# A change to a kernel

A Trainium2 kernel in raw Bass. Each change is traced through the code before it is run; then its result is given, and at the end why.

## The inputs

From the reference program:

~~~python
kernel_name = 'mk_gnn_resnorm_d1_gnn_r8_97a9ef'
~~~

The reference program's inputs, by name, type and shape:

~~~text
x: float32 [6250, 128]
src: int32 [206250]
dst: int32 [206250]
edge_type_6: int32 [206250]
node_type_3: int32 [6250]
L0_gnn_Wk: float32 [2, 3, 128, 128]
L0_gnn_Wq: float32 [2, 3, 128, 128]
L0_gnn_Wv: float32 [2, 3, 128, 128]
L0_gnn_Wa: float32 [2, 3, 128, 128]
L0_gnn_pri: float32 [2, 8, 6]
L0_gnn_Watt: float32 [2, 8, 6, 16, 16]
L0_gnn_Wmsg: float32 [2, 8, 6, 16, 16]
L0_gnn_skip: float32 [2, 3]
~~~

## The kernel

This version passes the check below. Parts that the changes do not touch are left out, as marked.

~~~python
from contextlib import ExitStack
import concourse.bass as bass
from concourse import mybir
ALU = mybir.AluOpType
ACT = mybir.ActivationFunctionType
F32 = mybir.dt.float32
BF16 = mybir.dt.bfloat16
I32 = mybir.dt.int32
X_AXIS = mybir.AxisListType.X
P = 128
N, D, H = 6250, 128, 8
HD = D // H
NT, ET, L = 3, 6, 2
E = 206250
EPS = 1e-5
BIG = 2.0 ** 100
TE = P
CT = P // H
QT = 4
# ... lines 20 to 22 left out
NG = -(-TILES // P)
# ... lines 24 to 26 left out
NPAD = 6400
NB = 256
NBLK = NPAD // NB
XT = -(-N // P)
XR = N - (XT - 1) * P
ROW = 2 * D
# ... lines 33 to 47 left out
class Chunk:
    def __init__(self, l, turn, k):
        self.l, self.turn, self.k = l, turn, k
        self.c = turn * 6 + k
        self.par, self.tri = k % 2, k % 3
        self.all = l * NCH + self.c
        self.use = l * -(-(NCH - self.par) // 2) + (turn * 3 + k // 2)
        self.use3 = l * -(-(NCH - self.tri) // 3) + (turn * 2 + k // 3)
    def quarters(self, q):
        return self.all * NQ + (q + 1)
    def before(self, n):
        if isinstance(self.turn, int) and self.c < n:
            return None
        return Chunk(self.l, self.turn, self.k - n)
def wait(eng, sem, value):
    if not (isinstance(value, int) and value <= 0):
        eng.wait_ge(sem, value)
def over_chunks(eng, l, body):
    def step(turn, k):
        chunks = [Chunk(l, turn, n) for n in (k, k - 1, k - 2, k + 1)]
        if isinstance(turn, int):
# ... lines 69 to 74 left out
    with eng.Fori(0, turns) as turn:
        for k in range(6):
            step(turn, peeled + k)
    for c in range(peeled + 6 * turns, NCH + 2):
        step(0, c)
def hgt_kernel(nc, x, src, dst, etype, ntype, Wk, Wq, Wv, Wa, pri, Watt, Wmsg, skip, out):
    table = nc.dram_tensor("kv_table", [NPAD * ET, ROW], F32).ap()
    queries = nc.dram_tensor("queries", [NPAD, D], F32).ap()
# ... lines 83 to 86 left out
    with ExitStack() as kept:
        def sb(name, shape, dt=F32, ctx=kept):
            return ctx.enter_context(nc.sbuf_tensor(name, shape, dt))
        def sem(name):
            return kept.enter_context(nc.semaphore(name))
        banks = [kept.enter_context(nc.psum_tensor(f"bank{i}", [P, 512], F32)) for i in range(8)]
        x_t = sb("x_t", [P, NPAD])
        acc = sb("acc", [P, NPAD])
        ntype_b = sb("ntype_b", [P, NPAD], BF16)
        windows = sb("windows", [1, TILES], I32)
        edge_ix = sb("edge_ix", [P, NCH, 2 * CT], I32)
        ident = sb("ident", [P, P])
        ramp = sb("ramp", [P, TE])
        tile_sel = sb("tile_sel", [P, CT])
        head_sel = sb("head_sel", [P, H])
        head_rep = sb("head_rep", [H, P])
        head_exp = sb("head_exp", [H, P])
        head_sum = sb("head_sum", [P, 2 * P - H])
        lane = sb("lane", [P, 1])
        prepare(nc, sb, sem, banks, x, src, dst, etype, ntype, x_t, ntype_b, edge_ix, windows, ident,
                ramp, tile_sel, head_sel, head_rep, head_exp, head_sum, lane, dst_pad, places, edge_masks,
                tile_masks)
        node_sems = {n: sem(n) for n in (
            "w_in", "bd_zero", "bd_scaled", "masked", "tables_kv", "kvq_done", "kv_sb", "q_sb", "tables_mm", "evac_act",
            "evac_dve", "query_out", "acc_zero")}
# ... lines 112 to 119 stand in the diff
                  head_rep, head_exp, head_sum, lane, table, queries, places, edge_masks, tile_masks)
            node_out(nc, l, out_sems, banks, x_t, acc, ntype_b, ident, Wa, skip, x, out)
def prepare(nc, sb, sem, banks, x, src, dst, etype, ntype, x_t, ntype_b, edge_ix, windows, ident, ramp,
            tile_sel, head_sel, head_rep, head_exp, head_sum, lane, dst_pad, places, edge_masks, tile_masks):
    with ExitStack() as ctx:
        dst_i = sb("dst_i", [P, NG, TE], I32, ctx)
        src_i = sb("src_i", [P, NG, TE], I32, ctx)
        et_i = sb("et_i", [P, NG, TE], I32, ctx)
        dst_f = sb("dst_f", [P, NG, TE], F32, ctx)
        row_f = sb("row_f", [P, NG, TE], F32, ctx)
        rel_f = sb("rel_f", [P, NG, TE], F32, ctx)
        rel_h = sb("rel_h", [P, NG, TE], BF16, ctx)
        ntype_i = sb("ntype_i", [P, N], I32, ctx)
        masks = sb("masks", [P, NG, M_W], BF16, ctx)
        x_in = sb("x_in", [P, XT, D], F32, ctx)
# ... lines 135 to 139 left out
        filled = sem("filled")
        edges_in = sem("edges_in")
        x_loaded = sem("x_loaded")
        ntype_in = sem("ntype_in")
        dst_padded = sem("dst_padded")
        ends_in = sem("ends_in")
        windows_in = sem("windows_in")
        ident_step = sem("ident_step")
        consts = sem("consts")
        prep = sem("prep")
        turned = sem("turned")
        put = sem("put")
        rows_made = sem("rows_made")
        masks_out = sem("masks_out")
        sels = sem("sels")
        places_made = sem("places_made")
        def tiles_view(a, g0, g1):
            return a[g0 * P * TE:g1 * P * TE].rearrange("(g p e) -> p g e", p=P, e=TE)
        with nc.Block() as block:
            @block.sync
            def _(sp):
                sp.dma_start(x_in[:, 0:XT - 1, :], x[0:(XT - 1) * P, :].rearrange("(b p) f -> p b f", p=P)).then_inc(x_loaded, 16)
                sp.dma_start(x_in[0:XR, XT - 1, :], x[(XT - 1) * P:N, :]).then_inc(x_loaded, 16)
# ... lines 163 to 168 left out
                sp.dma_start(ntype_i[:, :], ntype.rearrange("(a n) -> a n", a=1).to_broadcast([P, N])).then_inc(ntype_in, 16)
# ... lines 170 to 173 left out
                with nc.allow_non_contiguous_dma(reason="one node of each tile, once"):
# ... lines 175 to 189 left out
            @block.gpsimd
            def _(pool):
                pool.memset(dst_i[:, :, :], N).then_inc(filled, 1)
# ... lines 193 to 195 left out
                pool.memset(ident[:, :], 0.0).then_inc(ident_step, 1)
# ... lines 197 to 202 left out
                pool.affine_select(out=ident[:, :], in_=ident[:, :], compare_op=ALU.not_equal, fill=1.0,
# ... lines 204 to 220 left out
                pool.memset(x_t[:, N:NPAD], 0.0).then_inc(consts, 1)
                pool.memset(ntype_b[:, N:NPAD], 0.0).then_inc(consts, 1)
            @block.vector
            def _(dve):
                v = nc.vector
                dve.wait_ge(consts, 1)
                v.tensor_reduce(tile_sel[:, :], ident[:, :].rearrange("p (t h) -> p t h", h=H), X_AXIS, ALU.add).then_inc(sels, 1)
                v.tensor_reduce(head_sel[:, :], ident[:, :].rearrange("p (t h) -> p h t", h=H), X_AXIS, ALU.add).then_inc(sels, 1)
                dve.wait_ge(edges_in, 16 * 9)
                v.tensor_copy(dst_f[:, :, :], dst_i[:, :, :]).then_inc(prep, 1)
                v.scalar_tensor_tensor(row_f[:, :, :], src_i[:, :, :], float(ET), et_i[:, :, :], ALU.mult, ALU.add).then_inc(prep, 1)
                dve.wait_ge(prep, 1)
                first = dst_f[:, :, 0:1].to_broadcast([P, NG, TE])
                last = dst_f[:, :, TE - 1:TE].to_broadcast([P, NG, TE])
                d = dst_f[:, :, :]
                v.tensor_tensor(rel_f[:, :, :], d, first, ALU.subtract).then_inc(prep, 1)
# ... lines 237 to 239 left out
                v.tensor_copy(ntype_b[:, 0:N], ntype_i[:, :]).then_inc(places_made, 1)
# ... lines 241 to 243 left out
                v.tensor_tensor(masks[:, :, M_AM + 1:M_AM + TE], dst_f[:, :, 1:TE], dst_f[:, :, 0:TE - 1], ALU.is_equal).then_inc(prep, 1)
                v.tensor_tensor(masks[:, :, M_CM:M_CM + TE], d, first, ALU.is_equal).then_inc(prep, 1)
                v.tensor_tensor(masks[:, :, M_DM:M_DM + TE], d, last, ALU.is_equal).then_inc(prep, 1)
                dve.wait_ge(prep, 9)
                for k, (to, of, n) in enumerate(((M_A + 1, M_AM + 1, TE - 1), (M_C, M_CM, TE), (M_D, M_DM, TE))):
                    v.tensor_scalar(masks[:, :, to:to + n], masks[:, :, of:of + n], 1.0, BIG, ALU.subtract, ALU.mult).then_inc(prep, 2)
                dve.wait_ge(ends_in, 48)
                v.memset(rowm[:, :], 0.0).then_inc(rows_made, 1)
                v.tensor_tensor(goes_on[:, :], first_i[:, :], last_i[:, 0:CT], ALU.is_equal).then_inc(rows_made, 1)
                v.tensor_tensor(whole[:, :], first_i[:, :], last_i[:, 1:CT + 1], ALU.is_equal).then_inc(rows_made, 1)
                dve.wait_ge(rows_made, 3)
                f = R_W // 2
                v.tensor_tensor(rowm[:, f + R_A:f + R_A + CT], goes_on[:, :], whole[:, :], ALU.mult).then_inc(rows_made, 1)
                v.tensor_copy(rowm[:, f + R_C:f + R_C + CT], goes_on[:, :]).then_inc(rows_made, 1)
                v.tensor_copy(rowm[:, f + R_CR:f + R_CR + CT - 1], goes_on[:, 1:CT]).then_inc(rows_made, 1)
                v.tensor_tensor(rowm[:, f + R_AR:f + R_AR + CT - 1], goes_on[:, 1:CT], whole[:, 1:CT], ALU.mult).then_inc(rows_made, 1)
                dve.wait_ge(rows_made, 7)
                v.tensor_scalar(rowm[:, 0:f], rowm[:, f:2 * f], 1.0, BIG, ALU.subtract, ALU.mult).then_inc(rows_made, 2)
            @block.tensor
            def _(pe):
                pe.wait_ge(consts, 1)
                pe.wait_ge(x_loaded, 32)
                for g in range(NT_GROUPS):
                    if g >= 2:
                        pe.wait_ge(put, g - 1)
                    for k, b in enumerate(range(g * 4, min(g * 4 + 4, XT))):
                        n = P if b < XT - 1 else XR
                        last = nc.tensor.transpose(banks[g % 2][:, k * P:k * P + n], x_in[0:n, b, :], ident[0:n, 0:n])
                    last.then_inc(turned, 1)
                pe.wait_ge(prep, 3)
                for g in range(NG):
                    pe.wait_ge(put, NT_GROUPS + g - 1)
                    n = P if g < NG - 1 else GL
                    bank = banks[(NT_GROUPS + g) % 2]
                    nc.tensor.transpose(bank[:, 0:n], row_f[0:n, g, :], ident[0:n, 0:n])
                    nc.tensor.transpose(bank[:, P:P + n], rel_f[0:n, g, :], ident[0:n, 0:n]).then_inc(turned, 1)
            @block.scalar
            def _(act):
                a = nc.scalar
                for g in range(NT_GROUPS):
                    act.wait_ge(turned, g + 1)
                    n = min(N, (g + 1) * 4 * P) - g * 4 * P
                    a.activation(x_t[:, g * 4 * P:g * 4 * P + n], banks[g % 2][:, 0:n], ACT.Copy).then_inc(put, 1)
                for g in range(NG):
                    act.wait_ge(turned, NT_GROUPS + g + 1)
                    n = P if g < NG - 1 else GL
                    c0, c1 = g * P // CT, (g * P + n) // CT
                    bank = banks[(NT_GROUPS + g) % 2]
                    a.activation(edge_ix[:, c0:c1, 0:CT], bank[:, 0:n].rearrange("p (c t) -> p c t", t=CT), ACT.Copy)
                    a.activation(edge_ix[:, c0:c1, CT:2 * CT].bitcast(F32), bank[:, P:P + n].rearrange("p (c t) -> p c t", t=CT), ACT.Copy).then_inc(put, 1)
NT_GROUPS = -(-XT // 4)
def tables(nc, l, s, banks, x_t, acc, ntype_b, Wk, Wq, Wv, pri, Watt, Wmsg, table, queries):
    HALF = ET // 2 * D
    with ExitStack() as ctx:
        def sb(name, shape, dt=F32):
            return ctx.enter_context(nc.sbuf_tensor(f"tab_{name}_{l}", shape, dt))
# ... lines 300 to 302 left out
        masked = sb("masked", [P, NT, NB])
        kv_t = sb("kv_t", [P, 2, NB])
        q_rows = sb("q_rows", [P, 2, D])
        rows = sb("rows", [P, 2, ET, 2, D])
# ... lines 307 to 310 left out
        with nc.Block() as block:
            @block.sync
            def _(sp):
                for w, a in ((wk, Wk), (wv, Wv), (wq, Wq)):
                    sp.dma_start(w[:, :, :], a[l].rearrange("t k n -> k t n")).then_inc(s["w_in"], 16)
                with nc.allow_non_contiguous_dma(reason="48 values"):
                    sp.dma_start(prior[:, :], pri[l].rearrange("h (a t) -> h a t", a=1).to_broadcast([H, HD, ET])).then_inc(s["w_in"], 16)
                sp.wait_ge(s["bd_zero"], l + 1)
                for i, a in ((0, Watt), (1, Wmsg)):
                    for h in range(H):
                        r = slice(h * HD, (h + 1) * HD)
                        sp.dma_start(bd[r, i, :, r], a[l, h].rearrange("t d o -> d t o")).then_inc(s["w_in"], 16)
                with sp.Fori(0, NBLK) as b:
                    for i in range(2):
                        if i == 0:
                            sp.wait_ge(s["q_sb"], (blocks(b) + 1))
                            sp.dma_start(queries[bass.ds(b * NB, NB), :].rearrange("(i p) f -> p i f", p=P), q_rows[:, :, :]).then_inc(s["query_out"], 16)
                        sp.wait_ge(s["evac_act"], blocks(b) * 4 + 2 * (i + 1))
                        sp.wait_ge(s["evac_dve"], blocks(b) * 4 + 2 * (i + 1))
                        sp.dma_start(table[bass.ds(b * (NB * ET) + i * (P * ET), P * ET), :].rearrange("(p t) f -> p (t f)", t=ET),
                                     rows[:, i, :, :, :].rearrange("p t k f -> p (t k f)")).then_inc(s["table_out"][i], 16)
                sp.wait_ge(s["query_out"], (l + 1) * NBLK * 16)
                for i in range(2):
                    sp.wait_ge(s["table_out"][i], (l + 1) * NBLK * 16)
            @block.gpsimd
            def _(pool):
                pool.memset(bd[:, :, :, :], 0.0).then_inc(s["bd_zero"], 1)
                pool.memset(acc[:, :], 0.0).then_inc(s["acc_zero"], 1)
            @block.vector
            def _(dve):
                v = nc.vector
                def mask(b):
                    for t in range(NT):
                        v.scalar_tensor_tensor(masked[:, t, :], ntype_b[:, bass.ds(b * NB, NB)], float(t), x_t[:, bass.ds(b * NB, NB)],
                                               ALU.is_equal, ALU.mult).then_inc(s["masked"], 1)
# ... lines 346 to 356 left out
                def block_of(b, more, reuse):
                    if more:
                        dve.wait_ge(s["kvq_done"], (blocks(b) + 1))
                        mask(b + 1)
                    for i in evac(b):
                        if reuse:
                            dve.wait_ge(s["table_out"][i], (blocks(b) * 16))
# ... lines 364 to 368 left out
            def _(pe):
                t_ = nc.tensor
                pe.wait_ge(s["w_in"], 16 * loads * (l + 1))
                pe.wait_ge(s["bd_scaled"], l + 1)
                def block_of(b, reuse):
                    pe.wait_ge(s["masked"], (blocks(b) + 1) * NT)
                    if reuse:
                        pe.wait_ge(s["q_sb"], blocks(b))
                        pe.wait_ge(s["kv_sb"], blocks(b))
                    for i, w in enumerate((wk, wv)):
                        for t in range(NT):
                            last = t_.matmul(kv_ps[:, i * NB:(i + 1) * NB], w[:, t, :], masked[:, t, :], start=(t == 0), stop=(t == NT - 1))
                    last.then_inc(s["tables_kv"], 1)
                    for i in range(2):
                        for t in range(NT):
                            last = t_.matmul(q_ps[:, i * D:(i + 1) * D], masked[:, t, i * P:(i + 1) * P], wq[:, t, :], start=(t == 0), stop=(t == NT - 1))
                    last.then_inc(s["kvq_done"], 1)
                    pe.wait_ge(s["kv_sb"], (blocks(b) + 1))
                    for i in range(2):
                        for kv in range(2):
                            for hf in range(2):
                                if i == 1:
                                    pe.wait_ge(s["evac_dve" if kv else "evac_act"], blocks(b) * 4 + (hf + 1))
                                elif reuse:
                                    pe.wait_ge(s["evac_dve" if kv else "evac_act"], blocks(b) * 4 - 2 + (hf + 1))
                                t_.matmul(tab_ps[2 * kv + hf][:, 0:HALF], kv_t[:, kv, i * P:(i + 1) * P],
                                          bd[:, kv, 3 * hf:3 * hf + 3, :].rearrange("p t f -> p (t f)"), start=True, stop=True).then_inc(s["tables_mm"], 1)
                block_of(0, l > 0)
                with pe.Fori(1, NBLK) as b:
                    block_of(b, True)
            @block.scalar
            def _(act):
                a = nc.scalar
                def block_of(b, reuse):
                    act.wait_ge(s["tables_kv"], (blocks(b) + 1))
                    if reuse:
                        act.wait_ge(s["tables_mm"], blocks(b) * 8)
                    a.activation(kv_t[:, :, :], kv_ps[:, :].rearrange("p (k n) -> p k n", k=2), ACT.Copy).then_inc(s["kv_sb"], 1)
                    act.wait_ge(s["kvq_done"], (blocks(b) + 1))
                    if reuse:
                        act.wait_ge(s["query_out"], (blocks(b) * 16))
                    a.activation(q_rows[:, :, :], q_ps[:, 0:2 * D].rearrange("p (i f) -> p i f", i=2), ACT.Copy).then_inc(s["q_sb"], 1)
                    for i in range(2):
                        for hf in range(2):
                            act.wait_ge(s["tables_mm"], blocks(b) * 8 + (i * 4 + hf + 1))
                            if hf == 0 and reuse:
                                act.wait_ge(s["table_out"][i], (blocks(b) * 16))
                            a.activation(rows[:, i, 3 * hf:3 * hf + 3, 0, :], tab_ps[hf][:, 0:HALF].rearrange("p (t f) -> p t f", f=D), ACT.Copy).then_inc(s["evac_act"], 1)
                block_of(0, l > 0)
                with act.Fori(1, NBLK) as b:
                    block_of(b, True)
# ... lines 420 to 429 left out
def edges(nc, l, s, banks, acc, edge_ix, windows, ident, ramp, tile_sel, head_sel, head_rep, head_exp,
          head_sum, lane, table, queries, places, edge_masks, tile_masks):
    with ExitStack() as ctx:
        def sb(name, shape, dt=F32):
            return ctx.enter_context(nc.sbuf_tensor(f"edge_{name}_{l}", shape, dt))
# ... lines 435 to 476 left out
        with nc.Block() as block:
            @block.sync
            def _(sp):
                regs = [sp.alloc_register(f"sp_window_{l}_{k}") for k in range(QT)]
                def body(ch, prev, older, nxt):
                    if ch is None:
                        return
                    p, was = ch.par, ch.before(2)
                    if was:
                        sp.wait_ge(s["spread_made"], was.quarters(NQ - 1))
                    sp.dma_start(pl[p][:, :], places[bass.ds(ch.c * CT, CT), :].rearrange("(a t) e -> a (t e)", a=1).to_broadcast([P, CT * TE])).then_inc(s["places_in"][p], 16)
                    for q in range(NQ):
                        if was:
                            sp.wait_ge(s["q_spread"], was.quarters(q))
                        sp.load(regs, windows[0:1, bass.ds(ch.c * CT + q * QT, QT)])
                        for k in range(QT):
                            w = sp.snap(regs[k], min_val=0, max_val=N)
                            sp.dma_start(qw[p][:, q * QT + k, :], queries[bass.ds(w, TE), :]).then_inc(s["queries_in"][p][q], 16)
                    if was:
                        sp.wait_ge(s["stat_steps"], stat(was, STEPS[-1]))
                    sp.dma_start(em[p][:, :], edge_masks[bass.ds(ch.c * CT, CT), :].rearrange("t (a m) -> t a m", a=1).to_broadcast([CT, H, M_W])).then_inc(s["masks_in"][p], 16)
                    sp.dma_start(tm[p][:, :], tile_masks[bass.ds(ch.c, 1), :].to_broadcast([H, R_W])).then_inc(s["masks_in"][p], 16)
                over_chunks(sp, l, body)
            @block.gpsimd
            def _(pool):
# ... lines 502 to 525 left out
            def _(act):
                a = nc.scalar
                def build(ch, q):
# ... lines 529 to 533 left out
                    for k in range(QT):
                        j = q * QT + k
                        last = a.activation(dist[q % 2][:, k, :], ramp[:, :], ACT.Abs, bias=rel[:, j:j + 1], scale=-1.0)
# ... lines 537 to 591 left out
            def _(pe):
                t_ = nc.tensor
                def spread_queries(ch, q, first):
# ... lines 595 to 598 left out
                    for k in range(QT):
                        last = t_.matmul(qe_ps[q % 2][:, k * TE:(k + 1) * TE], qw[ch.par][:, q * QT + k, :], spread[q % 2][:, k, :], start=True, stop=True)
                    last.then_inc(s["q_spread"], 1)
                def turn_keys(ch, q, first):
# ... lines 603 to 605 left out
                    for k in range(QT):
                        last = t_.transpose(kt_ps[q % 2][:, k * TE:(k + 1) * TE], kv[ch.tri][:, q * QT + k, 0:D], ident[:, :])
                    last.then_inc(s["keys_t"], 1)
                def sum_heads(ch, q):
                    pe.wait_ge(s["products"], ch.quarters(q))
                    for k in range(QT):
                        j = q * QT + k
                        last = t_.matmul(scores_t(ch), head_sum[:, P - H - H * j:2 * P - H - H * j], prod[q % 2][:, k * TE:(k + 1) * TE],
                                         start=(j == 0), stop=(j == CT - 1))
                    last.then_inc(s["scores"], 1)
                def sum_messages(ch, q, first):
# ... lines 617 to 621 left out
                    for k in range(QT):
                        last = t_.matmul(ag_ps[q % 2][:, k * TE:(k + 1) * TE], msg[:, q * QT + k, :], onehot[ch.par][:, q * QT + k, :], start=True, stop=True)
# ... lines 624 to 630 left out
                def body(ch, prev, older, nxt):
# ... lines 632 to 664 left out
                    if prev:
                        pe.wait_ge(s["stat_steps"], stat(prev, "weights"))
                        t_.transpose(wts_ps(prev), wave["wts"][:, :], ident[:, :]).then_inc(s["pe_steps"], 1)
                        pe.wait_ge(s["stat_steps"], stat(prev, "acc_factor"))
                        pe.wait_ge(s["act_steps"], act_stat(prev, "weights_sb"))
                        t_.matmul(factor_ps(prev), head_exp[:, :], factor[:, :], start=True, stop=True).then_inc(s["pe_steps"], 1)
# ... lines 671 to 678 left out
            @block.vector
            def _(dve):
                v = nc.vector
                regs = [dve.alloc_register(f"dve_window_{l}_{k}") for k in range(CT + 1)]
                for i in range(2):
                    v.memset(state[i][:, 0:1], -BIG if i == 0 else 0.0).then_inc(s["carry_init"], 1)
                def product(ch, q):
                    dve.wait_ge(s["keys_t"], ch.quarters(q))
                    dve.wait_ge(s["q_spread_sb"], ch.quarters(q))
                    wait(dve, s["scores"], ch.quarters(q) - 2)
                    v.tensor_tensor(prod[q % 2][:, :], kt_ps[q % 2][:, :], qe[q % 2][:, :], ALU.mult).then_inc(s["products"], 1)
                def message(ch, q):
                    w = wts_e[:, q * QT * H:(q + 1) * QT * H].rearrange("p (k h) -> p k h", h=H).unsqueeze(3).to_broadcast([P, QT, H, HD])
                    was = ch.quarters(q) - NQ
                    wait(dve, s["summed"], was)
                    v.tensor_tensor(msg[:, q * QT:(q + 1) * QT, :].rearrange("p k (h d) -> p k h d", h=H),
                                    kv[ch.tri][:, q * QT:(q + 1) * QT, D:2 * D].rearrange("p k (h d) -> p k h d", h=H), w, ALU.mult).then_inc(s["messages"], 1)
                def add(ch, j, at):
# ... lines 697 to 700 left out
                    v.tensor_tensor(acc[:, bass.ds(at[j], TE)], acc[:, bass.ds(at[j], TE)], ag_ps[q % 2][:, k * TE:(k + 1) * TE], ALU.add).then_inc(s["added"], 1)
                def adds(ch):
                    at = [dve.snap(r, min_val=0, max_val=N) for r in regs[0:CT]]
                    for j in range(CT):
                        yield add(ch, j, at)
                def carried(ch):
                    w = dve.snap(regs[CT], min_val=0, max_val=N)
# ... lines 708 to 710 left out
                    v.tensor_tensor(acc[:, bass.ds(w, 1)], acc[:, bass.ds(w, 1)], factor_ps(ch), ALU.mult).then_inc(s["added"], 1)
                def stats(ch, more):
# ... lines 713 to 725 left out
                    v.tensor_tensor_scan(W["fwd"][:, :], fwd_a, scores_t(ch), -BIG, ALU.add, ALU.max).then_inc(s["stat_steps"], 1)
                    own("run_max_fwd")
                    v.tensor_tensor_scan(rev(W["run"]), rev(m, TE, M_A + 1), rev(W["fwd"]), -BIG, ALU.add, ALU.max).then_inc(s["stat_steps"], 1)
                    own("run_max")
                    v.tensor_tensor(ends[0][:, :, :], W["run"][:, 0:TE:TE - 1].unsqueeze(2).to_broadcast([P, 2, CT]),
                                    tile_sel[:, :].unsqueeze(1).to_broadcast([P, 2, CT]), ALU.mult).then_inc(s["stat_steps"], 1)
                    yield
                    dve.wait_ge(s["pe_steps"], pe_stat(ch, "max_rows"))
                    v.tensor_tensor_scan(state[0][:, 1:CT + 1], t[:, R_A:R_A + CT], rows_ps(ch, 0)[:, CT:2 * CT], state[0][:, 0:1], ALU.add, ALU.max).then_inc(s["stat_steps"], 1)
                    own("max_carry")
                    v.tensor_tensor(sides[0][:, 0, :], state[0][:, 0:CT], t[:, R_C:R_C + CT], ALU.add).then_inc(s["stat_steps"], 1)
                    v.tensor_tensor(right[0][:, :], t[:, R_CR:R_CR + CT], rows_ps(ch, 0)[:, 1:CT + 1], ALU.add).then_inc(s["stat_steps"], 1)
# ... lines 738 to 740 left out
                    v.tensor_tensor_scan(rev(sides[0][:, 1, :], CT), rev(t, CT, R_AR), rev(right[0], CT), -BIG, ALU.add, ALU.max).then_inc(s["stat_steps"], 1)
# ... lines 742 to 744 left out
                    v.tensor_tensor(picked[0][:, :, :], cols_ps(ch, 0).rearrange("p (a t) -> p a t", a=2), tile_sel[:, :].unsqueeze(1).to_broadcast([P, 2, CT]), ALU.mult).then_inc(s["stat_steps"], 1)
                    own("max_pick")
                    v.tensor_reduce(cols[0][:, :], picked[0][:, :, :], X_AXIS, ALU.add).then_inc(s["stat_steps"], 1)
                    own("max_picked")
                    v.scalar_tensor_tensor(W["first"][:, :], m[:, M_C:M_C + TE], cols[0][:, 0:1], W["run"][:, :], ALU.add, ALU.max).then_inc(s["stat_steps"], 1)
                    own("max_first")
                    v.scalar_tensor_tensor(W["all"][:, :], m[:, M_D:M_D + TE], cols[0][:, 1:2], W["first"][:, :], ALU.add, ALU.max).then_inc(s["stat_steps"], 1)
                    own("max_all")
                    v.tensor_tensor(W["shift"][:, :], scores_t(ch), W["all"][:, :], ALU.subtract).then_inc(s["stat_steps"], 1)
                    v.tensor_tensor(alpha_arg[:, :], cols[0][0:H, 0:1], W["all"][0:H, 0:1], ALU.subtract).then_inc(s["stat_steps"], 1)
                    yield
                    dve.wait_ge(s["act_steps"], act_stat(ch, "exps"))
                    v.tensor_tensor_scan(W["fwd"][:, :], m[:, M_AM:M_AM + TE], W["ea"][:, :], 0.0, ALU.mult, ALU.add).then_inc(s["stat_steps"], 1)
                    own("run_sum_fwd")
                    v.tensor_tensor_scan(rev(W["run"]), rev(m, TE, M_A + 1), rev(W["fwd"]), 0.0, ALU.add, ALU.max).then_inc(s["stat_steps"], 1)
                    own("run_sum")
                    v.tensor_tensor(ends[1][:, :, :], W["run"][:, 0:TE:TE - 1].unsqueeze(2).to_broadcast([P, 2, CT]),
                                    tile_sel[:, :].unsqueeze(1).to_broadcast([P, 2, CT]), ALU.mult).then_inc(s["stat_steps"], 1)
                    v.tensor_tensor(state[1][:, 0:1], state[1][:, 0:1], alpha[:, :], ALU.mult).then_inc(s["stat_steps"], 1)
# ... lines 764 to 766 left out
                    v.tensor_tensor_scan(state[1][:, 1:CT + 1], t[:, f + R_A:f + R_A + CT], rows_ps(ch, 1)[:, CT:2 * CT], state[1][:, 0:1], ALU.mult, ALU.add).then_inc(s["stat_steps"], 1)
                    own("sum_carry")
                    v.tensor_tensor(sides[1][:, 0, :], state[1][:, 0:CT], t[:, f + R_C:f + R_C + CT], ALU.mult).then_inc(s["stat_steps"], 1)
                    v.tensor_tensor(right[1][:, :], t[:, f + R_CR:f + R_CR + CT], rows_ps(ch, 1)[:, 1:CT + 1], ALU.mult).then_inc(s["stat_steps"], 1)
                    own("sum_right_in")
                    v.tensor_tensor(right[1][:, :], right[1][:, :], state[1][:, 1:CT + 1], ALU.add).then_inc(s["stat_steps"], 1)
                    own("sum_right_top")
                    v.tensor_tensor_scan(rev(sides[1][:, 1, :], CT), rev(t, CT, f + R_AR), rev(right[1], CT), 0.0, ALU.mult, ALU.max).then_inc(s["stat_steps"], 1)
                    yield
                    dve.wait_ge(s["pe_steps"], pe_stat(ch, "sum_cols"))
                    v.tensor_tensor(picked[1][:, :, :], cols_ps(ch, 1).rearrange("p (a t) -> p a t", a=2), tile_sel[:, :].unsqueeze(1).to_broadcast([P, 2, CT]), ALU.mult).then_inc(s["stat_steps"], 1)
                    own("sum_pick")
                    v.tensor_reduce(cols[1][:, :], picked[1][:, :, :], X_AXIS, ALU.add).then_inc(s["stat_steps"], 1)
                    own("sum_picked")
                    v.scalar_tensor_tensor(W["first"][:, :], m[:, M_CM:M_CM + TE], cols[1][:, 0:1], W["run"][:, :], ALU.mult, ALU.add).then_inc(s["stat_steps"], 1)
                    own("sum_first")
                    v.scalar_tensor_tensor(W["all"][:, :], m[:, M_DM:M_DM + TE], cols[1][:, 1:2], W["first"][:, :], ALU.mult, ALU.max).then_inc(s["stat_steps"], 1)
                    own("sum_all")
                    v.reciprocal(W["inv"][:, :], W["all"][:, :]).then_inc(s["stat_steps"], 1)
                    own("sum_inverse")
                    v.tensor_tensor(W["wts"][:, :], W["ea"][:, :], W["inv"][:, :], ALU.mult).then_inc(s["stat_steps"], 1)
                    v.tensor_tensor(factor[:, :], state[1][:, 0:1], W["inv"][0:H, 0:1], ALU.mult).then_inc(s["stat_steps"], 1)
# ... lines 789 to 791 left out
                def body(ch, prev, older, nxt):
                    if older and prev:
                        dve.load(regs, windows[0:1, bass.ds(older.c * CT, CT + 1)])
                    elif older:
                        dve.load(regs[0:CT], windows[0:1, bass.ds(older.c * CT, CT)])
                    elif prev:
                        dve.load(regs[CT:], windows[0:1, bass.ds(prev.c * CT, 1)])
                    more = adds(older) if older else iter(())
                    parts = stats(prev, more) if prev else iter(range(6))
# ... lines 801 to 804 left out
                    for _ in more:
                        pass
                    if prev:
                        dve.wait_ge(s["act_steps"], act_stat(prev, "weights_sb"))
                        for q in range(NQ):
                            message(prev, q)
                        carried(prev)
                over_chunks(dve, l, body)
def node_out(nc, l, s, banks, x_t, acc, ntype_b, ident, Wa, skip, x, out):
    last_layer = l == L - 1
    with ExitStack() as ctx:
        def sb(name, shape, dt=F32):
            return ctx.enter_context(nc.sbuf_tensor(f"out_{name}_{l}", shape, dt))
        wa = sb("wa", [P, NT, D])
        gate_in = sb("gate_in", [P, NT])
        gate_exp = sb("gate_exp", [P, NT])
        gate = sb("gate", [P, NT])
        rest = sb("rest", [P, NT])
# ... lines 823 to 862 stand in the diff
                v.reciprocal(gate[:, :], gate_exp[:, :]).then_inc(s["gates"], 1)
                dve.wait_ge(s["gates"], g + 2)
                v.tensor_scalar(rest[:, :], gate[:, :], -1.0, 1.0, ALU.mult, ALU.add).then_inc(s["gates"], 1)
                dve.wait_ge(s["gates"], g + 3)
                for t in range(NT):
# ... lines 868 to 960 stand in the diff
    import numpy as _np
    import concourse.bacc as _bacc
    from concourse import mybir as _mybir
    from concourse.bass_utils import run_bass_kernel_spmd as _run
    nc = _bacc.Bacc("TRN2", target_bir_lowering=False, num_devices=1)
    arrays, args = {}, []
    for name in _INS:
        a = _np.ascontiguousarray(inputs[name])
        arrays[f"in_{name}"] = a
        args.append(nc.dram_tensor(f"in_{name}", a.shape, _mybir.dt.from_np(a.dtype), kind="ExternalInput").ap())
    result = nc.dram_tensor("out_x", (N, D), _mybir.dt.float32, kind="ExternalOutput").ap()
    hgt_kernel(nc, *args, result)
    r = _run(nc, [arrays], core_ids=[0])
    return r.results[0]["out_x"]
~~~

## The check

Each version is built for the chip and then run in the instruction-level simulator with its race detector on. The run must end, and the outputs must be finite and agree with the reference within bounds. A version can fail by a data race, a semaphore race, a deadlock, NaN or inf, wrong values, a read of memory that it has not written, or a refusal by the build. The simulator fills memory that was never written with NaN and refuses most reads of bytes that still belong to an earlier tile.

## Change 1, to the kernel above

~~~diff
--- before.py
+++ after.py
@@ -112,8 +112,9 @@
         node_sems["table_out"] = [sem(f"table_out_{i}") for i in range(2)]
         edge_sems = edge_semaphores(sem)
         out_sems = {n: sem(n) for n in (
-            "wa_in", "neg_exp", "gates", "wa_scaled", "h_masked", "mixed", "x_new", "x_rows", "rows_t",
-            "resid", "stats", "aggr", "root", "norm_step", "normed", "stored")}
+            "wa_in", "neg_exp", "gates", "wa_scaled", "cols_masked", "mixed", "x_new", "x_rows", "rows_t",
+            "resid", "eps", "stats", "aggr", "root", "inverse", "normed")}
+        out_sems["stored"] = [sem(f"stored_{i}") for i in range(2)]
         for l in range(L):
             tables(nc, l, node_sems, banks, x_t, acc, ntype_b, Wk, Wq, Wv, pri, Watt, Wmsg, table, queries)
             edges(nc, l, edge_sems, banks, acc, edge_ix, windows, ident, ramp, tile_sel, head_sel,
@@ -823,40 +824,43 @@
         w_h = sb("w_h", [P, NT, D])
         w_x = sb("w_x", [P, NT, D])
         masked = [sb(f"masked{i}", [P, 2 * NT, NB]) for i in range(2)]
-        fresh = sb("fresh", [P, NB])
-        rows = sb("x_rows", [P, D])
-        resid = sb("resid", [P, D])
-        stats = sb("stats", [P, 6])
-        mv = sb("mv", [P, 2])
-        eps = sb("eps", [P, 1])
-        root = sb("root", [P, 1])
-        inv = sb("inv", [P, 1])
-        normed = sb("normed", [P, D])
         mix_ps, row_ps = banks[0:2], banks[2:4]
-        used = NBLK if not last_layer else -(-N // NB)
+        if last_layer:
+            fresh = [sb(f"fresh{i}", [P, NB]) for i in range(2)]
+            rows = sb("x_rows", [P, XT * D])
+            eps = sb("eps", [P, 1])
+            resid = [sb(f"resid{i}", [P, 2, D]) for i in range(2)]
+            stats = [sb(f"stats{i}", [P, 2, 6]) for i in range(2)]
+            mv = [sb(f"mv{i}", [P, 2, 2]) for i in range(2)]
+            root = [sb(f"root{i}", [P, 2]) for i in range(2)]
+            inv = [sb(f"inv{i}", [P, 2]) for i in range(2)]
+            normed = [sb(f"normed{i}", [P, 2, D]) for i in range(2)]
+        def mixed(b):
+            return b + (l * NBLK + 1)
         with nc.Block() as block:
             @block.sync
             def _(sp):
                 sp.dma_start(wa[:, :, :], Wa[l].rearrange("t k n -> k t n")).then_inc(s["wa_in"], 16)
                 sp.dma_start(gate_in[:, :], skip[l:l + 1, :].to_broadcast([P, NT])).then_inc(s["wa_in"], 16)
                 if last_layer:
-                    def tile(i, n):
-                        sp.wait_ge(s["resid"], i)
-                        sp.dma_start(rows[0:n, :], x[bass.ds(i * P, n), :]).then_inc(s["x_rows"], 16)
-                        sp.wait_ge(s["normed"], i + 1)
-                        sp.dma_start(out[bass.ds(i * P, n), :], normed[0:n, :]).then_inc(s["stored"], 16)
-                    sp.dma_start(rows[:, :], x[0:P, :]).then_inc(s["x_rows"], 16)
-                    sp.wait_ge(s["normed"], 1)
-                    sp.dma_start(out[0:P, :], normed[:, :]).then_inc(s["stored"], 16)
-                    with sp.Fori(1, XT - 1) as i:
-                        tile(i, P)
-                    tile(XT - 1, XR)
-                    sp.wait_ge(s["stored"], 16 * XT)
+                    by_tile = rows[:, :].rearrange("p (t f) -> p t f", f=D)
+                    full = XT - 1
+                    sp.dma_start(by_tile[:, 0:full, :], x[0:full * P, :].rearrange("(t p) f -> p t f", p=P)).then_inc(s["x_rows"], 16)
+                    sp.dma_start(by_tile[0:XR, full, :], x[full * P:N, :]).then_inc(s["x_rows"], 16)
+                    def store(b, i):
+                        sp.wait_ge(s["normed"], b + 1)
+                        sp.dma_start(out[bass.ds(b * NB, NB), :].rearrange("(t p) f -> p t f", p=P), normed[i][:, :, :]).then_inc(s["stored"][i], 16)
+                    with sp.Fori(0, NBLK // 2) as b:
+                        for i in range(2):
+                            store(b * 2 + i, i)
+                    sp.wait_ge(s["normed"], NBLK)
+                    sp.dma_start(out[full * P:N, :], normed[0][0:XR, 0, :]).then_inc(s["stored"][0], 16)
+                    for i in range(2):
+                        sp.wait_ge(s["stored"][i], 16 * ((NBLK + 1 - i) // 2))
             @block.vector
             def _(dve):
                 v = nc.vector
-                v.memset(eps[:, :], EPS).then_inc(s["gates"], 1)
-                g = l * 4 + 1
+                g = l * 3
                 dve.wait_ge(s["neg_exp"], l + 1)
                 v.tensor_scalar(gate_exp[:, :], gate_exp[:, :], 1.0, None, ALU.add).then_inc(s["gates"], 1)
                 dve.wait_ge(s["gates"], g + 1)
@@ -868,93 +872,127 @@
                     v.tensor_scalar(w_h[:, t, :], wa[:, t, :], gate[:, t:t + 1], None, ALU.mult).then_inc(s["wa_scaled"], 1)
                     v.tensor_scalar(w_x[:, t, :], ident[:, :], rest[:, t:t + 1], None, ALU.mult).then_inc(s["wa_scaled"], 1)
                 def mask(b, i):
-                    for k, of in enumerate((acc, x_t)):
+                    if not (isinstance(b, int) and b < 2):
+                        dve.wait_ge(s["mixed"], mixed(b - 2))
+                    for k, of in enumerate((x_t, acc)):
                         for t in range(NT):
-                            v.scalar_tensor_tensor(masked[i][:, k * NT + t, :], ntype_b[:, bass.ds(b * NB, NB)], float(t), of[:, bass.ds(b * NB, NB)],
-                                                   ALU.is_equal, ALU.mult).then_inc(s["h_masked"], 1)
-                def norm(i, k, n):
-                    st = s["norm_step"]
-                    dve.wait_ge(s["x_rows"], (i + 1) * 16)
-                    dve.wait_ge(s["rows_t"], (i + 1))
-                    wait(dve, s["normed"], i)
-                    v.tensor_tensor(resid[0:n, :], rows[0:n, :], row_ps[k][0:n, 0:D], ALU.add).then_inc(s["resid"], 1)
-                    dve.wait_ge(s["resid"], (i + 1))
-                    v.bn_stats(stats[0:n, :], resid[0:n, :]).then_inc(st, 1)
-                    dve.wait_ge(st, i * 3 + 1)
+                            last = v.scalar_tensor_tensor(masked[i][:, k * NT + t, :], ntype_b[:, bass.ds(b * NB, NB)], float(t), of[:, bass.ds(b * NB, NB)],
+                                                          ALU.is_equal, ALU.mult)
+                    last.then_inc(s["cols_masked"], 1)
+                def residual(b, i, full=True):
+                    n, tiles = (P, 2) if full else (XR, 1)
+                    dve.wait_ge(s["rows_t"], b + 1)
+                    if not (isinstance(b, int) and b < 2):
+                        dve.wait_ge(s["normed"], b - 1)
+                    v.tensor_tensor(resid[i][0:n, 0:tiles, :], rows[0:n, bass.ds(b * NB, tiles * D)].rearrange("p (t f) -> p t f", f=D),
+                                    row_ps[i][0:n, 0:tiles * D].rearrange("p (t f) -> p t f", f=D), ALU.add).then_inc(s["resid"], 1)
+                    dve.wait_ge(s["resid"], b + 1)
                     dve.nop(nofuse=True)
-                    v.bn_aggr(mv[0:n, :], stats[0:n, :]).then_inc(st, 1)
-                    dve.wait_ge(s["root"], (i + 1))
-                    v.reciprocal(inv[0:n, :], root[0:n, :]).then_inc(st, 1)
-                    dve.wait_ge(st, i * 3 + 3)
-                    if not (isinstance(i, int) and i == 0):
-                        dve.wait_ge(s["stored"], i * 16)
-                    v.tensor_scalar(normed[0:n, :], resid[0:n, :], mv[0:n, 0:1], inv[0:n, 0:1], ALU.subtract, ALU.mult).then_inc(s["normed"], 1)
-                if not last_layer:
-                    mask(0, 0)
-                    with dve.Fori(0, (NBLK - 1) // 2) as b:
-                        dve.wait_ge(s["mixed"], b * 2 + 1)
-                        mask(b * 2 + 1, 1)
-                        dve.wait_ge(s["mixed"], b * 2 + 2)
-                        mask(b * 2 + 2, 0)
-                else:
-                    m0 = NBLK
-                    mask(0, 0)
-                    with dve.Fori(0, (NBLK - 1) // 2) as b:
-                        for i in range(2):
-                            dve.wait_ge(s["mixed"], b * 2 + (m0 + i + 1))
-                            mask(b * 2 + (i + 1), 1 - i)
-                            for k in range(2):
-                                norm(b * 4 + (i * 2 + k), k, P)
-                    norm(XT - 1, 0, XR)
+                    for k in range(tiles):
+                        v.bn_stats(stats[i][0:n, k, :], resid[i][0:n, k, :]).then_inc(s["stats"], 1)
+                    for k in range(tiles):
+                        dve.wait_ge(s["stats"], b * 2 + (k + 1))
+                        dve.nop(nofuse=True)
+                        v.bn_aggr(mv[i][0:n, k, :], stats[i][0:n, k, :]).then_inc(s["aggr"], 1)
+                def norm(turn, i, full=True):
+                    b = turn * 2 + i
+                    n, tiles = (P, 2) if full else (XR, 1)
+                    dve.wait_ge(s["root"], b + 1)
+                    v.reciprocal(inv[i][0:n, 0:tiles], root[i][0:n, 0:tiles]).then_inc(s["inverse"], 1)
+                    dve.wait_ge(s["inverse"], b + 1)
+                    if not (isinstance(turn, int) and turn < 1):
+                        dve.wait_ge(s["stored"][i], turn * 16)
+                    for k in range(tiles):
+                        last = v.tensor_scalar(normed[i][0:n, k, :], resid[i][0:n, k, :], mv[i][0:n, k, 0:1], inv[i][0:n, k:k + 1],
+                                               ALU.subtract, ALU.mult)
+                    last.then_inc(s["normed"], 1)
+                if last_layer:
+                    v.memset(eps[:, :], EPS).then_inc(s["eps"], 1)
+                    dve.wait_ge(s["x_rows"], 32)
+                for b in range(4):
+                    mask(b, b % 2)
+                    if last_layer and b >= 2:
+                        residual(b - 2, b % 2)
+                    if last_layer and b >= 3:
+                        norm(0, b - 3)
+                with dve.Fori(2, NBLK // 2) as b:
+                    for i in range(2):
+                        mask(b * 2 + i, i)
+                        if last_layer:
+                            residual(b * 2 + (i - 2), i)
+                            norm(b - (2 - i), 1 - i)
+                mask(NBLK - 1, 0)
+                if last_layer:
+                    for b in range(NBLK - 3, NBLK):
+                        residual(b, b % 2, b < NBLK - 1)
+                        norm((b - 1) // 2, 1 - b % 2)
+                    norm(NBLK // 2, 0, False)
             @block.scalar
             def _(act):
                 a = nc.scalar
                 act.wait_ge(s["wa_in"], 32 * (l + 1))
                 a.activation(gate_exp[:, :], gate_in[:, :], ACT.Exp, scale=-1.0).then_inc(s["neg_exp"], 1)
-                def block_of(b, i, full=True):
-                    act.wait_ge(s["mixed"], b + (l * NBLK + 1))
+                def block_of(b, i):
+                    act.wait_ge(s["mixed"], mixed(b))
                     if not last_layer:
                         a.activation(x_t[:, bass.ds(b * NB, NB)], mix_ps[i][:, 0:NB], ACT.Copy).then_inc(s["x_new"], 1)
                         return
-                    if not (isinstance(b, int) and b == 0):
-                        act.wait_ge(s["rows_t"], b * 2)
-                    a.activation(fresh[:, :], mix_ps[i][:, 0:NB], ACT.Copy).then_inc(s["x_new"], 1)
-                    for k in range(2 if full else 1):
-                        t = b * 2 + k
-                        n = P if full else XR
-                        act.wait_ge(s["norm_step"], t * 3 + 2)
-                        a.activation(root[0:n, :], mv[0:n, 1:2], ACT.Sqrt, bias=eps[0:n, 0:1]).then_inc(s["root"], 1)
-                block_of(0, 0)
-                with act.Fori(0, (NBLK - 3) // 2) as b:
-                    block_of(b * 2 + 1, 1)
-                    block_of(b * 2 + 2, 0)
-                block_of(NBLK - 2, 1)
-                block_of(NBLK - 1, 0, False)
+                    if not (isinstance(b, int) and b < 2):
+                        act.wait_ge(s["rows_t"], b - 1)
+                    a.activation(fresh[i][:, :], mix_ps[i][:, 0:NB], ACT.Copy).then_inc(s["x_new"], 1)
+                def deviation(b, i, full=True):
+                    n, tiles = (P, 2) if full else (XR, 1)
+                    if not last_layer:
+                        return
+                    act.wait_ge(s["aggr"], b * 2 + tiles)
+                    if not (isinstance(b, int) and b < 2):
+                        act.wait_ge(s["inverse"], b - 1)
+                    a.activation(root[i][0:n, 0:tiles], mv[i][0:n, 0:tiles, 1:2].rearrange("p t a -> p (t a)"), ACT.Sqrt, bias=eps[0:n, 0:1]).then_inc(s["root"], 1)
+                if last_layer:
+                    act.wait_ge(s["eps"], 1)
+                for b in range(4):
+                    block_of(b, b % 2)
+                    if b >= 2:
+                        deviation(b - 2, b % 2)
+                with act.Fori(2, NBLK // 2) as b:
+                    for i in range(2):
+                        block_of(b * 2 + i, i)
+                        deviation(b * 2 + (i - 2), i)
+                block_of(NBLK - 1, 0)
+                for b in range(NBLK - 3, NBLK):
+                    deviation(b, b % 2, b < NBLK - 1)
             @block.tensor
             def _(pe):
                 t_ = nc.tensor
                 pe.wait_ge(s["wa_scaled"], 2 * NT * (l + 1))
-                def block_of(b, i, full=True):
-                    pe.wait_ge(s["h_masked"], b * (2 * NT) + (l * NBLK + 1) * 2 * NT)
-                    if not (isinstance(b, int) and b < 2 and l == 0):
-                        pe.wait_ge(s["x_new"], b + (l * NBLK - 1))
+                def mix(b, i):
+                    if not (isinstance(b, int) and b < 2):
+                        pe.wait_ge(s["x_new"], mixed(b - 2))
+                    pe.wait_ge(s["cols_masked"], mixed(b))
                     for k in range(2 * NT):
-                        w = w_h[:, k, :] if k < NT else w_x[:, k - NT, :]
+                        w = w_x[:, k, :] if k < NT else w_h[:, k - NT, :]
                         last = t_.matmul(mix_ps[i][:, 0:NB], w, masked[i][:, k, :], start=(k == 0), stop=(k == 2 * NT - 1))
                     last.then_inc(s["mixed"], 1)
-                    if last_layer:
-                        pe.wait_ge(s["x_new"], b + (l * NBLK + 1))
-                        if not (isinstance(b, int) and b == 0):
-                            pe.wait_ge(s["resid"], b * 2)
-                        for k in range(2 if full else 1):
-                            n = P if full else XR
-                            t_.transpose(row_ps[k][0:n, 0:D], fresh[:, k * P:k * P + n], ident[:, :]).then_inc(s["rows_t"], 1)
-                block_of(0, 0)
-                with pe.Fori(0, (NBLK - 3) // 2) as b:
-                    block_of(b * 2 + 1, 1)
-                    block_of(b * 2 + 2, 0)
-                block_of(NBLK - 2, 1)
-                block_of(NBLK - 1, 0, False)
+                def turn(b, i, full=True):
+                    if not last_layer:
+                        return
+                    pe.wait_ge(s["x_new"], mixed(b))
+                    if not (isinstance(b, int) and b < 2):
+                        pe.wait_ge(s["resid"], b - 1)
+                    n = P if full else XR
+                    for k in range(2 if full else 1):
+                        last = t_.transpose(row_ps[i][0:n, k * D:(k + 1) * D], fresh[i][:, k * P:k * P + n], ident[:, :])
+                    last.then_inc(s["rows_t"], 1)
+                mix(0, 0)
+                mix(1, 1)
+                turn(0, 0)
+                mix(2, 0)
+                turn(1, 1)
+                with pe.Fori(1, NBLK // 2) as b:
+                    for i in range(2):
+                        mix(b * 2 + (i + 1), 1 - i)
+                        turn(b * 2 + i, i)
+                turn(NBLK - 1, 0, False)
 _INS = ["x", "src", "dst", "edge_type_6", "node_type_3", "L0_gnn_Wk", "L0_gnn_Wq", "L0_gnn_Wv", "L0_gnn_Wa",
         "L0_gnn_pri", "L0_gnn_Watt", "L0_gnn_Wmsg", "L0_gnn_skip"]
 def kernel(**inputs):
~~~

### Trace

1. The diff, hunk by hunk.
- Semaphores: `h_masked` becomes `cols_masked`, `norm_step` is split into `stats`, `aggr` and `inverse`, `eps` is new, and `stored` becomes two.
- Buffers: `fresh`, `resid`, `stats`, `mv`, `root`, `inv` and `normed` are doubled. `rows` holds all of x. `row_ps` is banks 2 and 3.
- SP: two loads of x, then one store per block of 256 rows.
- Vector: `g = l * 3`, `mask` increments once per block, and the old `norm` is split into `residual` and `norm`.
- Scalar: `block_of` is split from `deviation`.
- Tensor: `mix` and `turn` are split, and the x terms come first.

2. Constants: 25 blocks (`NPAD` 6400 / 256), `XT` = 49, `XR` = 106, L = 2. `mixed(b)` = b + 25l + 1. Each layer makes 25 increments of `cols_masked`, `mixed` and `x_new`, so one formula serves all three.

3. Gates. With the `eps` memset removed from `gates`, each layer has three increments: the add, the reciprocal and `rest`. The waits g+1, g+2 and g+3 with g = 0 then 3 agree. `eps` is written on Vector with its own increment. Scalar waits `eps` ≥ 1 after issuing its Exp, and Vector's memset needs only that Exp, so no cycle forms.

4. Does one increment cover six mask instructions? `last.then_inc(s["cols_masked"], 1)` sits on the sixth. The Trainium skill (PSUM) gives VectorE a strict FIFO queue, and its VectorE page says the next op normally does not start until the pipeline empties. Held-instruction exceptions do not reorder these. All six are on Vector's in-order queue, so the sixth write ends last. PE reads after `cols_masked` ≥ `mixed(b)`.

5. Coverage of the loops.
- Vector masks: 0..3, then b = 2..11 gives 4..23, then 24.
- Residuals: 0 and 1, then 2b-2 and 2b-1 give 2..21, then 22, 23, 24.
- Norms: 0, then b = 2 gives blocks 1 and 2, b = 11 gives 19 and 20, then 21, 22, 23, 24.
- Scalar blocks: 0..3, 4..23, 24. Deviations: 0, 1, 2..21, 22..24.
- PE mixes: 0, 1, 2, then b = 1 gives 3 and 4, b = 11 gives 23 and 24. Turns: 0, 1, 2..23, 24.

Every list has 25 members in order, and parity matches the buffer argument everywhere, including `norm(b - (2 - i), 1 - i)`.

6. Buffer reuse.
- `masked[i]`: mask b waits `mixed(b-2)`.
- `mix_ps[i]`: mix b waits `x_new` ≥ `mixed(b-2)`, so Scalar's read has ended.
- `fresh[i]`: block b waits `rows_t` ≥ b-1, which is turn b-2.
- `row_ps[i]`: turn b waits `resid` ≥ b-1, and Vector reads after `rows_t` ≥ b+1. PE and Vector thus never share bank 2 or 3 at once.
- `resid[i]`, `stats[i]` and `mv[i]`: residual b waits `normed` ≥ b-1. Norm b-2 waited for its root, so Scalar's read of `mv` has ended too.
- `root[i]`: deviation b waits `inverse` ≥ b-1.

Two transposes now fill columns 0..255 of one bank. The Trainium skill (PSUM) says clearing bits leaves data in place, and neither transpose accumulates, so the first half survives.

7. Same-engine reads on Vector. `bn_stats` follows a wait on `resid` ≥ b+1. Each `bn_aggr` waits `stats` ≥ 2b+k+1, and the totals run to 48+1 = 49 at the short block. Scalar waits `aggr` ≥ 2b+2, or 49 at the end. The scalars `mv` and `inv` are ordered by `root` and `inverse`.

8. Stores. Buffer i takes block 2·turn+i. Norm waits `stored[i]` ≥ 16·turn before rewriting, so each semaphore has at most one store in flight. Norm 1 evaluates a runtime wait of 0, which is already met. Norm 20 needs 160 on `stored[0]`, ten earlier stores. SP stores 24 full blocks (rows 0..6143), then rows 6144..6249 after `normed` ≥ 25. The final waits are 16·13 = 208 and 16·12 = 192, matching 13 and 12 stores.

9. First reads of `rows`. Two loads raise `x_rows` to 32, and Vector waits for the full 32 before any residual. Block 23 reads columns 5888..6143. Block 24 reads 6144..6271 on 106 partitions, exactly the second load, and the row width is 49·128 = 6272. The short block uses tile 0 and n = 106 in transpose, residual, deviation, norm and store, so no unwritten partition is touched.

10. Can the four engines lock? PE issues mix0, mix1, turn0, mix2, turn1, mix3. Vector issues masks 0, 1, 2 before residual 0, so mix2 has its masks. Norm 0 needs deviation 0, which follows Scalar's block 2, needing mix2 and turn 0. Both precede any need for norm 0.

In the middle, Vector's mask 2b, residual 2b-2 and norm 2b-3 need mix 2b-2, turn 2b-2 (issued after mix 2b-1, whose mask is done) and deviation 2b-3 (after block 2b-1). All these are supplied. At the end mask 24 precedes residual 22, so mix 24 and turn 23 proceed, and deviations 22..24 follow block 24.

11. Values. Mask order (x_t, acc) is matched by `w_x` for k < 3 and `w_h` after. In layer 0 Scalar overwrites x_t block b only after `mixed(b)`, when its mask has been read.

12. Operands. The residual add has one PSUM input, and `bn_stats` sees 2-D slices. Is the Sqrt input legal? `mv[i][0:n, 0:tiles, 1:2].rearrange("p t a -> p (t a)")` merges a stride-2 dim with a size-one dim. The result is a plain step of 2 elements, two values against `root[i][0:n, 0:tiles]`, representable as one pattern. How the builder merges it is not shown in the code. Space growth is about 25 KiB for `rows` plus a few KiB, in a scope where the printed residents total about 85 KiB.

13. Every count and reuse closes. The riskiest new access is the rewrite of `normed[i]` beside an outstanding store, closed by `dve.wait_ge(s["stored"][i], turn * 16)`. The residual doubt is the merged Sqrt pattern. The forecast is a pass.

Verdict before the run: it passes the check (chance of passing: 85 in 100).

### Result

The version passed the check.

## Why change 1 passed

A near version was refused by the build:

~~~text
AssertionError: tensor_tensor on nc.gpsimd: is_equal with in0 dt.bfloat16, in1 dt.float32 and out dt.float32 has no Pool-engine datapath: with a floating-point out the Pool engine runs only pow, or add, subtract and mult on floating-point inputs (neuron-cc: NCC_IBIR766 "the Pool engine only supports pow/add/subtract/mult for float TensorTensor", or NCC_IXCG966 / NCC_IXCG083 when in0 is a 32- or 64-bit integer); use nc.vector.tensor_tensor
  line 121, in hgt_kernel: node_out(nc, l, out_sems, banks, x_t, acc, ntype_b, ident, Wa, skip, x, out)
  line 860, in node_out: @block.gpsimd
  line 876, in _: mask(0, 0)
[cut]
~~~

From that version to this one (the hunks that bear on the fault; 6 others are left out):

~~~diff
--- before.py
+++ after.py
@@ -851,33 +850,12 @@
                     def store(b, i):
                         sp.wait_ge(s["normed"], b + 1)
-                        sp.dma_start(out[bass.ds(b * NB, NB), :].rearrange("(t p) f -> p t f", p=P), normed[i][:, :, :]).then_inc(s["stored"], 16)
+                        sp.dma_start(out[bass.ds(b * NB, NB), :].rearrange("(t p) f -> p t f", p=P), normed[i][:, :, :]).then_inc(s["stored"][i], 16)
                     with sp.Fori(0, NBLK // 2) as b:
                         for i in range(2):
                             store(b * 2 + i, i)
                     sp.wait_ge(s["normed"], NBLK)
-                    sp.dma_start(out[full * P:N, :], normed[0][0:XR, 0, :]).then_inc(s["stored"], 16)
-                    sp.wait_ge(s["stored"], 16 * NBLK)
-            @block.gpsimd
-            def _(pool):
-                def mask(b, i):
-                    if not (isinstance(b, int) and b < 2):
-                        pool.wait_ge(s["mixed"], mixed(b - 2))
-                    of_type, xs = ntype_b[:, bass.ds(b * NB, NB)], x_t[:, bass.ds(b * NB, NB)]
-                    pool.nop(nofuse=True)
-                    for t in range(NT):
-                        pool.tensor_tensor(masked_x[i][:, t, :], of_type, types[:, t:t + 1].to_broadcast([P, NB]), ALU.is_equal).then_inc(s["x_is"], 1)
-                    pool.wait_ge(s["x_is"], mixed(b) * NT)
-                    pool.nop(nofuse=True)
-                    for t in range(NT):
-                        pool.tensor_tensor(masked_x[i][:, t, :], masked_x[i][:, t, :], xs, ALU.mult).then_inc(s["x_masked"], 1)
-                for t in range(NT):
-                    pool.memset(types[:, t:t + 1], float(t)).then_inc(s["types"], 1)
-                pool.wait_ge(s["types"], NT * (l + 1))
-                mask(0, 0)
-                mask(1, 1)
-                with pool.Fori(1, NBLK // 2) as b:
+                    sp.dma_start(out[full * P:N, :], normed[0][0:XR, 0, :]).then_inc(s["stored"][0], 16)
                     for i in range(2):
-                        mask(b * 2 + i, i)
-                mask(NBLK - 1, 0)
+                        sp.wait_ge(s["stored"][i], 16 * ((NBLK + 1 - i) // 2))
             @block.vector
             def _(dve):
@@ -897,7 +875,9 @@
                     if not (isinstance(b, int) and b < 2):
                         dve.wait_ge(s["mixed"], mixed(b - 2))
-                    for t in range(NT):
-                        v.scalar_tensor_tensor(masked_h[i][:, t, :], ntype_b[:, bass.ds(b * NB, NB)], float(t), acc[:, bass.ds(b * NB, NB)],
-                                               ALU.is_equal, ALU.mult).then_inc(s["h_masked"], 1)
+                    for k, of in enumerate((x_t, acc)):
+                        for t in range(NT):
+                            last = v.scalar_tensor_tensor(masked[i][:, k * NT + t, :], ntype_b[:, bass.ds(b * NB, NB)], float(t), of[:, bass.ds(b * NB, NB)],
+                                                          ALU.is_equal, ALU.mult)
+                    last.then_inc(s["cols_masked"], 1)
                 def residual(b, i, full=True):
                     n, tiles = (P, 2) if full else (XR, 1)
~~~

The mask is the place to look. It compares BF16 node types with a type number and multiplies by FP32 columns. This version keeps all six on Vector, in the fused form `v.scalar_tensor_tensor(masked[i][:, k * NT + t, :], ntype_b[...], float(t), of[...], ALU.is_equal, ALU.mult)`. That is the instruction form the kernel used before the change.

The near version moved the x half to Pool as `pool.tensor_tensor(masked_x[i][:, t, :], of_type, types[:, t:t + 1].to_broadcast([P, NB]), ALU.is_equal)`. The message names that operand set: in0 bfloat16, in1 float32, out float32, reached from `mask(0, 0)`. The deciding rule comes from the message: with a floating-point out, `tensor_tensor` on Pool runs only pow, or add, subtract and mult on floating-point inputs. The build therefore stopped.

Ordering then holds because one increment on the sixth mask covers all six on Vector's in-order queue, and PE waits `cols_masked` ≥ `mixed(b)`.

The near version also kept one `stored` semaphore for both buffers, so increments of a later store could help fill a wait meant for an earlier one; its reuse wait is not among the hunks shown. The DMA page warns of this, but that path was not run. Here `dve.wait_ge(s["stored"][i], turn * 16)` has at most one store in flight per semaphore.

On a chip. No chip run of this version is shown, and a pass in the simulator leaves that open.

The trace in hindsight. The forecast was right. Steps 4, 6 and 8 decided it: one `cols_masked` increment on the sixth Vector mask, two-deep reuse waits, and per-buffer stores, with 208 and 192 matching 13 and 12 stores. Recounting the 25 blocks, the 49 `stats` and `aggr` increments and the 6272 columns agrees.



The pass settles, for build and simulator, the doubt in step 12 about the merged `mv` pattern for Sqrt. Step 12's space remark was an estimate, since several residents depend on left-out constants. The operand check there did not cover the mask's engine and dtypes, which is what stopped the near version.

To carry over. When masking work is split or moved between Vector and Pool, check the operation together with the input and output dtypes against what that engine accepts, before tracing its semaphores. When stores alternate between two buffers, check that increments of the other buffer's store cannot meet the reuse wait.
